# Per-phase semaphore sets of the three decoder stages moved from generated namespaces to a class hierarchy

A Trainium2 kernel in raw Bass, reviewed for correctness before it was run.

## The reference

~~~python
import numpy as np
import jax
import jax.numpy as jnp
def _softmax(x, axis=-1):
    return jax.nn.softmax(x, axis=axis)
def _gelu(x):
    return jax.nn.gelu(x, approximate=True)
def _silu(x):
    return jax.nn.silu(x)
def _sigmoid(x):
    return jax.nn.sigmoid(x)
def _layernorm(x, axis=-1, eps=1e-05):
    m = jnp.mean(x, axis=axis, keepdims=True)
    v = jnp.var(x, axis=axis, keepdims=True)
    return (x - m) / jnp.sqrt(v + eps)
def _scatter_add(tgt, idx, src, axis=0):
    return tgt.at[idx].add(src)
def _segment_sum(src, seg, n):
    return jax.ops.segment_sum(src, seg, n)
kernel_name = 'mk_decoder_preln_d1_seqx_r4_13fee8'
def setup_inputs(seed: int=0):
    np.random.seed(seed)
    _w = jnp.asarray
    def _rec_inputs():
        import jax
        import jax.numpy as jnp
        _rk = jax.random.key(seed)
        x = -0.0002928 + 1 * jax.random.normal(jax.random.fold_in(_rk, 1), (16, 128, 256), jnp.float32)
        _lenS = 128 - jax.random.randint(jax.random.fold_in(_rk, 7), (16,), 0, max(1, 128 // 4) + 1, jnp.int32)
        _lenS2 = 128 - jax.random.randint(jax.random.fold_in(_rk, 8), (16,), 0, max(1, 128 // 4) + 1, jnp.int32)
        _ctx_1024P = jax.random.normal(jax.random.fold_in(_rk, 11), (16, 16, 256), jnp.float32)
        _ctx_1024c = jax.random.dirichlet(jax.random.fold_in(_rk, 511), 0.3 * jnp.ones((16,), jnp.float32), (16, 128))
        _ctx_1024t = jnp.einsum('bsk,bkd->bsd', _ctx_1024c, _ctx_1024P)
        _ctx_1024t = _ctx_1024t * jax.lax.rsqrt(jnp.mean(jnp.square(_ctx_1024t)) + 1e-12) * 0.953939
        ctx_1024 = -1.39393e-06 + 0.999914 * (_ctx_1024t + 0.3 * jax.random.normal(jax.random.fold_in(_rk, 611), (16, 128, 256), jnp.float32))
        return (x, ctx_1024)
    x, ctx_1024 = _rec_inputs()
    def _L0_attn_setup():
        import jax, jax.numpy as jnp
        import numpy as np
        H = 8
        HD = 64
        WIN = 64
        key = jax.random.key(seed)
        k1, k2, k3 = jax.random.split(key, 3)
        B, T, D = (1, 1024, 256)
        inner = H * HD
        x = jax.random.normal(k1, (B, T, D), dtype=jnp.float32)
        Wqkv = jax.random.normal(k2, (D, 3 * inner), dtype=jnp.float32) * D ** (-0.5)
        Wout = jax.random.normal(k3, (inner, D), dtype=jnp.float32) * inner ** (-0.5)
        return {'x': x, 'Wqkv': Wqkv, 'Wout': Wout}
    _L0_attn_all = _L0_attn_setup()
    _L0_attn_in = {k: v for k, v in _L0_attn_all.items() if k in ('Wqkv', 'Wout')}
    del _L0_attn_all
    def _L0_xattn_setup():
        import math
        import jax, jax.numpy as jnp
        import numpy as np
        H = 16
        D_MODEL = 256
        D_K = 64
        D_V = 64
        key = jax.random.key(seed)
        ks = jax.random.split(key, 7)
        b, n = (2, 512)
        scale = 1.0 / math.sqrt(D_MODEL)
        return {'q': jax.random.normal(ks[0], (b, n, D_MODEL), jnp.float32), 'k': jax.random.normal(ks[1], (b, n, D_MODEL), jnp.float32), 'v': jax.random.normal(ks[2], (b, n, D_MODEL), jnp.float32), 'w_q': jax.random.normal(ks[3], (H * D_K, D_MODEL), jnp.float32) * scale, 'w_k': jax.random.normal(ks[4], (H * D_K, D_MODEL), jnp.float32) * scale, 'w_v': jax.random.normal(ks[5], (H * D_V, D_MODEL), jnp.float32) * scale, 'w_o': jax.random.normal(ks[6], (D_MODEL, H * D_V), jnp.float32) * scale}
    _L0_xattn_all = _L0_xattn_setup()
    _L0_xattn_in = {k: v for k, v in _L0_xattn_all.items() if k in ('w_q', 'w_k', 'w_v', 'w_o')}
    del _L0_xattn_all
    def _L0_ffn_setup():
        import jax, jax.numpy as jnp
        import numpy as np
        EPS = 1e-06
        LN_EPS = 1e-05
        def _absmean_core(W):
            gamma = jnp.mean(jnp.abs(W)) + EPS
            Ws = W / gamma
            Wq = jnp.sign(Ws) * jnp.minimum(jnp.round(jnp.abs(Ws)), 1.0)
            return (Wq, gamma)
        @jax.custom_vjp
        def absmean(W):
            return _absmean_core(W)[0]
        def _absmean_fwd(W):
            Wq, gamma = _absmean_core(W)
            return (Wq, gamma)
        def _absmean_bwd(gamma, g):
            return (g / gamma,)
        absmean.defvjp(_absmean_fwd, _absmean_bwd)
        def layernorm(x, w, b, eps=LN_EPS):
            mu = jnp.mean(x, axis=-1, keepdims=True)
            var = jnp.mean((x - mu) ** 2, axis=-1, keepdims=True)
            return (x - mu) * jax.lax.rsqrt(var + eps) * w + b
        key = jax.random.key(seed)
        k1, k2, k3 = jax.random.split(key, 3)
        d, h = (256, 1024)
        B, T = (8, 512)
        return {'x': jax.random.normal(k1, (B, T, d), jnp.float32), 'W_fc': jax.random.normal(k2, (h, d), jnp.float32), 'ln_w': jnp.ones((h,), jnp.float32), 'ln_b': jnp.zeros((h,), jnp.float32), 'W_proj': jax.random.normal(k3, (d, h), jnp.float32)}
    _L0_ffn_all = _L0_ffn_setup()
    _L0_ffn_in = {k: v for k, v in _L0_ffn_all.items() if k in ('W_fc', 'ln_w', 'ln_b', 'W_proj')}
    del _L0_ffn_all
    return {'x': x, 'ctx_1024': ctx_1024, 'L0_attn_Wqkv': _L0_attn_in['Wqkv'], 'L0_attn_Wout': _L0_attn_in['Wout'], 'L0_xattn_w_q': _L0_xattn_in['w_q'], 'L0_xattn_w_k': _L0_xattn_in['w_k'], 'L0_xattn_w_v': _L0_xattn_in['w_v'], 'L0_xattn_w_o': _L0_xattn_in['w_o'], 'L0_ffn_W_fc': _L0_ffn_in['W_fc'], 'L0_ffn_ln_w': _L0_ffn_in['ln_w'], 'L0_ffn_ln_b': _L0_ffn_in['ln_b'], 'L0_ffn_W_proj': _L0_ffn_in['W_proj']}
def reference(x, ctx_1024, L0_attn_Wqkv, L0_attn_Wout, L0_xattn_w_q, L0_xattn_w_k, L0_xattn_w_v, L0_xattn_w_o, L0_ffn_W_fc, L0_ffn_ln_w, L0_ffn_ln_b, L0_ffn_W_proj):
    import jax
    import jax.numpy as jnp
    def _L0_attn_ref(x, Wqkv, Wout):
        import jax, jax.numpy as jnp
        import numpy as np
        H = 8
        HD = 64
        WIN = 64
        B, T, D = x.shape
        scale = HD ** (-0.5)
        half = HD // 2
        qkv = (x @ Wqkv).reshape(B, T, 3, H, HD).transpose(2, 0, 3, 1, 4)
        q, k, v = (qkv[0], qkv[1], qkv[2])
        inv_freq = 1.0 / 10000.0 ** (jnp.arange(0, HD, 2, dtype=jnp.float32) / HD)
        t = jnp.arange(T, dtype=jnp.float32)
        freqs = jnp.outer(t, inv_freq)
        cos = jnp.cos(freqs)[None, None]
        sin = jnp.sin(freqs)[None, None]
        def rope(u):
            u1, u2 = (u[..., :half], u[..., half:])
            return jnp.concatenate([u1 * cos - u2 * sin, u1 * sin + u2 * cos], axis=-1)
        q = rope(q)
        k = rope(k)
        attn = jnp.einsum('bhqd,bhkd->bhqk', q, k) * scale
        i = jnp.arange(T)[:, None]
        j = jnp.arange(T)[None, :]
        mask = (j <= i) & (j > i - WIN)
        attn = jnp.where(mask[None, None], attn, -jnp.inf)
        attn = jax.nn.softmax(attn, axis=-1)
        out = jnp.einsum('bhqk,bhkd->bhqd', attn, v)
        out = out.transpose(0, 2, 1, 3).reshape(B, T, H * HD)
        return out @ Wout
    def _L0_xattn_ref(q, k, v, w_q, w_k, w_v, w_o):
        import math
        import jax, jax.numpy as jnp
        import numpy as np
        H = 16
        D_MODEL = 256
        D_K = 64
        D_V = 64
        b, n, _ = q.shape
        qh = (q @ w_q.T).reshape(b, n, H, D_K).transpose(0, 2, 1, 3)
        kh = (k @ w_k.T).reshape(b, n, H, D_K).transpose(0, 2, 1, 3)
        vh = (v @ w_v.T).reshape(b, n, H, D_V).transpose(0, 2, 1, 3)
        scores = jnp.einsum('bhid,bhjd->bhij', qh, kh) / math.sqrt(D_K)
        causal = jnp.tril(jnp.ones((n, n), dtype=bool))
        scores = jnp.where(causal[None, None], scores, -jnp.inf)
        attn = jax.nn.softmax(scores, axis=-1)
        out = jnp.einsum('bhij,bhjd->bhid', attn, vh)
        out = out.transpose(0, 2, 1, 3).reshape(b, n, H * D_V)
        return out @ w_o.T
    def _L0_ffn_ref(x, W_fc, ln_w, ln_b, W_proj):
        import jax, jax.numpy as jnp
        import numpy as np
        EPS = 1e-06
        LN_EPS = 1e-05
        def _absmean_core(W):
            gamma = jnp.mean(jnp.abs(W)) + EPS
            Ws = W / gamma
            Wq = jnp.sign(Ws) * jnp.minimum(jnp.round(jnp.abs(Ws)), 1.0)
            return (Wq, gamma)
        @jax.custom_vjp
        def absmean(W):
            return _absmean_core(W)[0]
        def _absmean_fwd(W):
            Wq, gamma = _absmean_core(W)
            return (Wq, gamma)
        def _absmean_bwd(gamma, g):
            return (g / gamma,)
        absmean.defvjp(_absmean_fwd, _absmean_bwd)
        def layernorm(x, w, b, eps=LN_EPS):
            mu = jnp.mean(x, axis=-1, keepdims=True)
            var = jnp.mean((x - mu) ** 2, axis=-1, keepdims=True)
            return (x - mu) * jax.lax.rsqrt(var + eps) * w + b
        h = jnp.einsum('btd,hd->bth', x, absmean(W_fc))
        h = jax.nn.gelu(h, approximate=False)
        h = layernorm(h, ln_w, ln_b)
        return jnp.einsum('bth,dh->btd', h, absmean(W_proj))
    x = x + _L0_attn_ref(_layernorm(x, axis=-1), L0_attn_Wqkv, L0_attn_Wout)
    x = x + _L0_xattn_ref(_layernorm(x, axis=-1), ctx_1024, ctx_1024, L0_xattn_w_q, L0_xattn_w_k, L0_xattn_w_v, L0_xattn_w_o)
    x = x + _L0_ffn_ref(_layernorm(x, axis=-1), L0_ffn_W_fc, L0_ffn_ln_w, L0_ffn_ln_b, L0_ffn_W_proj)
    return x
_drawn_inputs = setup_inputs
def setup_inputs(seed=0):
    import zlib
    import numpy as np
    out = dict(_drawn_inputs(seed))
    spreads = {'L0_ffn_ln_w': (1.0, 0.2), 'L0_ffn_ln_b': (0.0, 0.1)}
    factors = {}
    for name, (base, spread) in spreads.items():
        noise = np.random.default_rng([zlib.crc32(name.encode()), seed]).standard_normal(out[name].shape)
        drawn = base * np.exp(spread * noise) if base else spread * noise
        out[name] = jnp.asarray(drawn.astype(out[name].dtype))
    for name, factor in factors.items():
        out[name] = (out[name] * factor).astype(out[name].dtype)
    return out
~~~

## The kernel before

This version passed the check below.

Parts that the change does not touch are left out, as marked.

~~~python
from contextlib import ExitStack
from types import SimpleNamespace
import concourse.bass as bass
from concourse import mybir
F32 = mybir.dt.float32
F32R = mybir.dt.float32r
BF16 = mybir.dt.bfloat16
ALU = mybir.AluOpType
ACT = mybir.ActivationFunctionType
AX_X = mybir.AxisListType.X
P = 128
B, T, D = 16, 128, 256
NB = 2
G = B // NB
GT = NB * T
DC = D // P
HD = 64
H1 = 8
H2 = 16
I1 = H1 * HD
I2 = H2 * HD
F = 1024
FC = F // P
TH = 4
T1 = NB * H1 // TH
T2 = NB * H2 // TH
WP = 8
SCALE = HD ** -0.5
LN_EPS = 1e-5
GAMMA_EPS = 1e-6
def decoder_program(nc, x_d, ctxT_d, wqkv_d, wout_d, wx_d, wfcT_d, wprojT_d, lnw_d, lnb_d, const_d, out_d):
    with ExitStack() as ctx:
        nxt = [nc.sbuf_base + (-nc.sbuf_base) % 32]
        def region(nbytes):
            at = nxt[0]
            nxt[0] = at + nbytes
            return at
        def sb(name, shape, dt=F32, at=None):
            n = 2 if dt == BF16 else 4
            for s in shape[1:]:
                n *= s
            if at is None:
                at = region(n + (-n) % 32)
            return nc.alloc_sbuf_tensor_at(name, shape, dt, offset=at)
        def sem(name):
            return ctx.enter_context(nc.semaphore(name))
        x_sb = sb("x_sb", [P, B, D])
        const = sb("const", [P, 5, P])
        cos_t, sin_t, ident = const[:, 0, :], const[:, 1, :], const[:, 2, :]
        mask_w = sb("mask_w", [P, TH, P], BF16)
        mask_c = sb("mask_c", [P, TH, P], BF16)
        ident_b = sb("ident_b", [P, P], BF16)
        ones_t = sb("ones_t", [P, P])
        lnw_bc = sb("lnw_bc", [P, F])
        lnb_bc = sb("lnb_bc", [P, F])
        xn = sb("xn", [P, NB, D])
        xh = sb("xh", [P, DC, GT], F32R)
        xl = sb("xl", [P, DC, GT], F32R)
        stats = sb("stats", [P, NB, 6])
        mv = sb("mv", [P, NB, 2])
        vareps = sb("vareps", [P, NB])
        rstd = sb("rstd", [P, NB])
        scratch = sb("scratch", [P, 1])
        neghalf = sb("neghalf", [P, NB])
        mx = sb("mx", [P, 4, TH])
        sm = sb("sm", [P, 4, TH])
        rc = sb("rc", [P, 4, TH])
        prob = sb("prob", [P, 4, TH * P])
        probT = sb("probT", [P, 2, TH * P])
        oh = sb("oh", [P, NB, H2 // 2, P], F32R)
        ol = sb("ol", [P, NB, H2 // 2, P], F32R)
        stage = sb("stage", [P, F])
        gstats = sb("gstats", [P, NB, 2, 6])
        gmv = sb("gmv", [P, NB, 2])
        gvareps = sb("gvareps", [P, NB])
        grstd = sb("grstd", [P, NB])
# ... lines 77 to 80 left out
        r_q = region(H2 // 2 * GT * 4)
        qA = sb("qA", [P, 2, 2, GT], at=r_q)
        qB = sb("qB", [P, H2 // 2, GT], at=r_q)
        r_k = region(16384)
        kA = sb("kA", [P, 2, 2, NB, TH, P], at=r_k)
        kB = sb("kB", [P, H2 // 2, NB, 2, P], at=r_k)
        hTh = sb("hTh", [P, NB, FC, P], F32R, at=r_k)
        hTl = sb("hTl", [P, NB, FC, P], F32R, at=r_k + 8192)
        r_v = region(8192)
        vA = sb("vA", [P, NB, I1], at=r_v)
        vB = sb("vB", [P, NB, I2], at=r_v)
        g = sb("g", [P, NB, F], at=r_v)
        r_m = region(8192)
        ropec = sb("ropec", [P, 2, 2, GT], at=r_m)
        ropes = sb("ropes", [P, 2, 2, GT], at=r_m + 4096)
        craw = sb("craw", [P, DC, GT], at=r_m)
        ch = sb("ch", [P, DC, GT], F32R, at=r_m + 2048)
        cl = sb("cl", [P, DC, GT], F32R, at=r_m + 4096)
        r_1 = region(32768)
        w1h = sb("w1h", [P, DC, 3 * I1], F32R, at=r_1)
        w1l = sb("w1l", [P, DC, 3 * I1], F32R, at=r_1 + 12288)
        woh = sb("woh", [P, I1 // P, D], F32R, at=r_1 + 24576)
        wol = sb("wol", [P, I1 // P, D], F32R, at=r_1 + 28672)
        fraw = sb("fraw", [P, 2, DC * F], at=r_1)
        wfc = sb("wfc", [P, DC, F], F32R, at=r_1 + 16384)
        wpj = sb("wpj", [P, FC, D], F32R, at=r_1 + 24576)
        r_2 = region(65536)
        w1raw = sb("w1raw", [P, DC, 3 * I1], at=r_2)
        woraw = sb("woraw", [P, I1 // P, D], at=r_2 + 12288)
        w2 = sb("w2", [P, 2, WP, F], F32R, at=r_2)
        assert nxt[0] <= nc.sbuf_usable_end, nxt[0]
        def ps(name):
            return ctx.enter_context(nc.psum_tensor(name, [P, 512], F32))
        ps_s = [ps("ps_s0"), ps("ps_s1")]
        ps_t = ps("ps_t")
        ps_p = [ps("ps_p0"), ps("ps_p1")]
        ps_o = [ps("ps_o0"), ps("ps_o1")]
        ps_x = ps("ps_x")
        ld_x0, ld_xr, ld_c, ld_w1, ld_wo, ld_ln = (sem(n) for n in ("ld_x0", "ld_xr", "ld_c", "ld_w1", "ld_wo", "ld_ln"))
        ld_w2, ld_ctx, ld_f, st_out = (sem(n) for n in ("ld_w2", "ld_ctx", "ld_f", "st_out"))
        masks_ready, k_zeroed, kB_zeroed, ones_ready = (sem(n) for n in ("masks_ready", "k_zeroed", "kB_zeroed", "ones_ready"))
        w1h_ready, w1l_ready, wo_ready, woh_done = (sem(n) for n in ("w1h_ready", "w1l_ready", "wo_ready", "woh_done"))
        w2_hi, w2_ready = sem("w2_hi"), sem("w2_ready")
        abs_summed, gam_summed, thr_step, tern_neg, tern_ready = (
            sem(n) for n in ("abs_summed", "gam_summed", "thr_step", "tern_neg", "tern_ready"))
        def phase(tag, names):
            return SimpleNamespace(**{n: sem(f"{tag}_{n}") for n in names.split()})
        LN = "stats_done aggr_done vareps_done rstd_ready xn_ready lnt_done xh_ready xl_ready "
        PJ = "pj_ready "
        AT = ("s_ready maxed subbed exped summed rc_ready normed transposed pt_ready av_done oh_ready ol_ready "
              "out_ready resid_done ")
        A = phase("a", LN + PJ + AT + "roped k_step qk_ready")
        A.T, A.U, A.half = T1, 6, T1 // NB
        X = phase("b", LN + PJ + AT + "ch_done cl_ready v_ready q_ready ka_ready kd_ready")
        X.T, X.U, X.half = T2, 12, T2 // NB
        A.v_ready = sem("a_v_ready")
        C = phase("c", LN + PJ + "g_ready gstats_done gaggr_done gvareps_done grstd_ready gscaled gn_ready "
                  "gt_ready hh_ready hl_ready out_ready resid_done")
        C.U = 4
        def bcast(ap, n):
            return ap.unsqueeze(2).to_broadcast([P, ap.shape[1], n])
        def f32(ap):
            return ap.bitcast(F32)
        def wait_if(engine, semaphore, value):
            if not isinstance(value, int) or value > 0:
                engine.wait_ge(semaphore, value)
        block = ctx.enter_context(nc.Block())
        @block.sync
        def _(sp):
            x_v = x_d.rearrange("(b t) d -> t b d", t=T)
            sp.dma_start(x_sb[:, 0:NB, :], x_v[:, 0:NB, :]).then_inc(ld_x0, 16)
            sp.dma_start(w1raw[:, :, :], wqkv_d.rearrange("(c p) n -> p c n", p=P)).then_inc(ld_w1, 16)
            sp.dma_start(const[:, :, :], const_d.rearrange("p (k n) -> p k n", k=5)).then_inc(ld_c, 16)
            sp.dma_start(woraw[:, :, :], wout_d.rearrange("(c p) n -> p c n", p=P)).then_inc(ld_wo, 16)
            sp.dma_start(x_sb[:, NB:B, :], x_v[:, NB:B, :]).then_inc(ld_xr, 16)
            sp.dma_start(lnw_bc[:, :], lnw_d.partition_broadcast(P)).then_inc(ld_ln, 16)
            sp.dma_start(lnb_bc[:, :], lnb_d.partition_broadcast(P)).then_inc(ld_ln, 16)
            def w2_load(i):
                wait_if(sp, w2_ready, i)
                sp.dma_start(stage[:, :], wx_d[bass.ds(i, 1), :, :].rearrange("a p n -> p (a n)")).then_inc(ld_w2, 16)
            w2_load(0)
            with sp.Fori(1, WP) as i:
                w2_load(i)
            ctx_v = ctxT_d.rearrange("(c p) n -> p c n", p=P)
            def ctx_load(n):
                wait_if(sp, X.cl_ready, n)
                sp.dma_start(craw[:, :, :], ctx_v[:, :, bass.ds(n * GT, GT)]).then_inc(ld_ctx, 16)
            sp.wait_ge(A.qk_ready, 4 * G)
            ctx_load(0)
            sp.wait_ge(A.out_ready, NB * G)
            sp.dma_start(fraw[:, 0, :].rearrange("p (c n) -> p c n", c=DC),
                         wfcT_d.rearrange("(c p) n -> p c n", p=P)).then_inc(ld_f, 16)
            sp.dma_start(fraw[:, 1, :].rearrange("p (c n) -> p c n", c=FC),
                         wprojT_d.rearrange("(c p) n -> p c n", p=P)).then_inc(ld_f, 16)
            with sp.Fori(1, G) as n:
                ctx_load(n)
            out_v = out_d.rearrange("(b t) d -> t b d", t=T)
            with sp.Fori(0, G) as i:
                sp.wait_ge(C.resid_done, i + 1)
                sp.dma_start(out_v[:, bass.ds(NB * i, NB), :], x_sb[:, bass.ds(NB * i, NB), :]).then_inc(st_out, 16)
            sp.wait_ge(st_out, 16 * G)
        @block.tensor
        def _(pe):
            mm = nc.tensor.matmul
            def product(out, lh, ll, rh, rl, first, last):
                mm(out, lh, rh, start=first, stop=False)
                mm(out, lh, rl, start=False, stop=False)
                return mm(out, ll, rh, start=False, stop=last)
            def ln_transposes(ph, n):
                pe.wait_ge(ph.xn_ready, n + 1)
                for b in range(NB):
                    for c in range(DC):
                        last = nc.tensor.transpose(ps_x[:, c * GT + b * T:c * GT + (b + 1) * T],
                                                   xn[:, b, c * P:(c + 1) * P], ident)
                last.then_inc(ph.lnt_done, 1)
            def unit_bank(freed, n, u):
                done, per_group, count = freed[u]
                wait_if(pe, done, n * per_group + count)
                return ps_p[u % 2]
            a_freed = [(A.roped, 4, 0), (A.v_ready, 2, 0), (A.roped, 4, 1), (A.roped, 4, 2), (A.roped, 4, 3),
                       (A.v_ready, 2, 1)]
            x_freed = [(X.v_ready, 4, 0), (X.v_ready, 4, 0), (X.v_ready, 4, 1), (X.v_ready, 4, 2),
                       (X.q_ready, 4, 1), (X.q_ready, 4, 2), (X.q_ready, 4, 3), (X.q_ready, 4, 4),
                       (X.ka_ready, 2, 1), (X.ka_ready, 2, 2), (X.kd_ready, 2, 1), (X.kd_ready, 2, 2)]
            c_freed = [(C.g_ready, 4, 0), (C.g_ready, 4, 0), (C.g_ready, 4, 1), (C.g_ready, 4, 2)]
            def tr(ph, i, t):
                pe.wait_ge(ph.normed, i * ph.T + t + 1)
                wait_if(pe, ph.pt_ready, i * ph.T + t)
                for h in range(TH):
                    last = nc.tensor.transpose(ps_t[:, h * P:(h + 1) * P],
                                               prob[:, t % 4, h * P:(h + 1) * P], ident)
                last.then_inc(ph.transposed, 1)
            def av(ph, i, t, v):
                pe.wait_ge(ph.pt_ready, i * ph.T + t + 1)
                wait_if(pe, ph.ol_ready, i * ph.T + max(t - 1, 0))
                b, q = t // ph.half, t % ph.half
                for h in range(TH):
                    head, col = q * TH + h, (h // 2) * P
                    last = mm(ps_o[t % 2][HD * (h % 2):HD * (h % 2 + 1), col:col + P],
                              v[:, b, head * HD:(head + 1) * HD], probT[:, t % 2, h * P:(h + 1) * P],
                              start=True, stop=True)
                last.then_inc(ph.av_done, 1)
            def project_out(ph, i, b, wh, wl, nj):
                pe.wait_ge(ph.ol_ready, i * ph.T + (b + 1) * ph.half)
                for j in range(nj):
                    last = product(ps_x[:, b * D:(b + 1) * D], oh[:, b, j, :], ol[:, b, j, :], wh(j), wl(j),
                                   j == 0, j == nj - 1)
                last.then_inc(ph.out_ready, 1)
            def a_lnt(n):
                if not isinstance(n, int) or n >= 2:
                    wait_if(pe, A.resid_done, n - 1)
                ln_transposes(A, n)
            def a_qk(n, c, u):
                bank = unit_bank(a_freed, n, u)
                pe.wait_ge(A.xl_ready, n + 1)
                for ab in range(2):
                    col = (2 * c + ab) * P
                    for d in range(DC):
                        last = product(bank[:, ab * GT:(ab + 1) * GT], w1h[:, d, col:col + P], w1l[:, d, col:col + P],
                                       xh[:, d, :], xl[:, d, :], d == 0, d == DC - 1)
                last.then_inc(A.pj_ready, 1)
            def a_v(n, b, u):
                bank = unit_bank(a_freed, n, u)
                for d in range(DC):
                    last = product(bank[:, :], xh[:, d, b * T:(b + 1) * T], xl[:, d, b * T:(b + 1) * T],
                                   w1h[:, d, 2 * I1:], w1l[:, d, 2 * I1:], d == 0, d == DC - 1)
                last.then_inc(A.pj_ready, 1)
            def a_s(i, t):
                b, hg = t // A.half, t % A.half
                wait_if(pe, A.subbed, i * T1 + max(t - 1, 0))
                pe.wait_ge(A.qk_ready, 4 * i + 4)
                mm(ps_s[t % 2][:, :], ident_b[:, :], mask_w[:, :, :], start=True, stop=False)
                for ab in range(2):
                    last = mm(ps_s[t % 2][:, :], qA[:, hg, ab, b * T:(b + 1) * T], kA[:, hg, ab, b, :, :],
                              start=False, stop=ab == 1)
                last.then_inc(A.s_ready, 1)
            def a_out(i, b):
                project_out(A, i, b, lambda j: woh[:, j, :], lambda j: wol[:, j, :], I1 // P)
# ... lines 259 to 269 left out
            def a_step(i, n):
# ... lines 271 to 281 left out
                tr(A, i, 1)
                pe.wait_ge(A.v_ready, NB * i + NB)
                av(A, i, 0, vA)
                if n is not None:
# ... lines 286 to 294 left out
                if n is not None:
                    a_v(n, 1, 5)
                    pe.wait_ge(A.xl_ready, n + 1)
                a_out(i, 0)
                a_out(i, 1)
# ... lines 300 to 305 left out
            def b_lnt(n):
                if isinstance(n, int) and n == 0:
                    pe.wait_ge(A.resid_done, G)
                else:
                    wait_if(pe, X.resid_done, n - 1)
                ln_transposes(X, n)
            def b_pairs(n, c, u, base, src_h, src_l, ready):
                bank = unit_bank(x_freed, n, u)
                pe.wait_ge(ready, n + 1)
                for s in range(2):
                    col = (2 * c + s) * P
                    for d in range(DC):
                        last = product(bank[:, s * GT:(s + 1) * GT], wx(0, base + d, col, col + P),
                                       wx(1, base + d, col, col + P), src_h[:, d, :], src_l[:, d, :],
                                       d == 0, d == DC - 1)
                last.then_inc(X.pj_ready, 1)
            def b_q(n, c, u):
                b_pairs(n, c, u, 0, xh, xl, X.xl_ready)
            def b_k(n, c, u):
                b_pairs(n, c, u, 2, ch, cl, X.cl_ready)
            def b_v(n, b, s, u):
                bank = unit_bank(x_freed, n, u)
                pe.wait_ge(X.cl_ready, n + 1)
                for d in range(DC):
                    last = product(bank[:, :], ch[:, d, b * T:(b + 1) * T], cl[:, d, b * T:(b + 1) * T],
                                   wx(0, 4 + d, s * 512, s * 512 + 512), wx(1, 4 + d, s * 512, s * 512 + 512),
                                   d == 0, d == DC - 1)
                last.then_inc(X.pj_ready, 1)
            def b_s(i, t):
                b, q = t // X.half, t % X.half
                wait_if(pe, X.subbed, i * T2 + max(t - 1, 0))
                pe.wait_ge(X.q_ready, 4 * i + 4)
                pe.wait_ge(X.ka_ready, 2 * i + 2)
                pe.wait_ge(X.kd_ready, 2 * i + 2)
                mm(ps_s[t % 2][:, :], ident_b[:, :], mask_c[:, :, :], start=True, stop=False)
                for s in range(2):
                    pair = 2 * q + s
                    last = mm(ps_s[t % 2][:, s * 2 * P:(s + 1) * 2 * P], qB[:, pair, b * T:(b + 1) * T],
                              kB[:, pair, b, :, :], start=False, stop=s == 1)
                last.then_inc(X.s_ready, 1)
            def b_out(i, b):
                project_out(X, i, b, lambda j: wx(0, 6 + j // 4, j % 4 * D, j % 4 * D + D),
# ... lines 348 to 362 left out
            def b_step(i, n):
# ... lines 364 to 367 left out
                else:
                    pe.wait_ge(X.resid_done, G - 1)
                    gamma_total()
                b_s(i, 2)
                b_s(i, 3)
                pe.wait_ge(X.v_ready, 4 * i + 4)
                for t in range(4):
                    tr(X, i, t)
# ... lines 376 to 390 left out
                if n is not None:
                    b_q(n, 2, 4)
                    b_q(n, 3, 5)
                    pe.wait_ge(X.xl_ready, n + 1)
                else:
                    pe.wait_ge(thr_step, 1)
# ... lines 397 to 413 left out
            def c_fc(n, b, s):
                u = 2 * b + s
                bank = unit_bank(c_freed, n, u)
                pe.wait_ge(C.xl_ready, n + 1)
                for d in range(DC):
                    w = wfc[:, d, s * 512:(s + 1) * 512]
                    mm(bank[:, :], xh[:, d, b * T:(b + 1) * T], w, start=d == 0, stop=False)
                    last = mm(bank[:, :], xl[:, d, b * T:(b + 1) * T], w, start=False, stop=d == DC - 1)
                last.then_inc(C.pj_ready, 1)
            def c_tr(i, b):
                pe.wait_ge(C.gn_ready, NB * i + b + 1)
                wait_if(pe, C.hl_ready, 2 * (NB * i + b))
                for j in range(FC):
                    last = nc.tensor.transpose(ps_s[j // 4][:, j % 4 * P:(j % 4 + 1) * P],
                                               g[:, b, j * P:(j + 1) * P], ident)
                last.then_inc(C.gt_ready, 1)
            def c_out(i, b):
                pe.wait_ge(C.hl_ready, 2 * (NB * i + b + 1))
                wait_if(pe, C.resid_done, i)
                for j in range(FC):
                    mm(ps_o[0][:, b * D:(b + 1) * D], hTh[:, b, j, :], wpj[:, j, :], start=j == 0, stop=False)
                    last = mm(ps_o[0][:, b * D:(b + 1) * D], hTl[:, b, j, :], wpj[:, j, :], start=False, stop=j == FC - 1)
                last.then_inc(C.out_ready, 1)
            def c_lnt(n):
                if isinstance(n, int) and n == 0:
                    pe.wait_ge(X.resid_done, G)
                else:
                    wait_if(pe, C.xl_ready, n)
                ln_transposes(C, n)
            c_lnt(0)
# ... lines 444 to 465 left out
        def _(act):
            def copy(out, in_):
                return nc.scalar.activation(out, in_, ACT.Copy)
            def x_hi(ph, n):
                act.wait_ge(ph.lnt_done, n + 1)
                wait_if(act, ph.pj_ready, n * ph.U)
                copy(xh[:, :, :], ps_x[:, :].rearrange("p (c n) -> p c n", c=DC)).then_inc(ph.xh_ready, 1)
            def exp(ph, i, t):
                act.wait_ge(ph.subbed, i * ph.T + t + 1)
                nc.scalar.activation(prob[:, t % 4, :], prob[:, t % 4, :], ACT.Exp, scale=SCALE).then_inc(ph.exped, 1)
            def pt_copy(ph, i, t):
                act.wait_ge(ph.transposed, i * ph.T + t + 1)
                wait_if(act, ph.av_done, i * ph.T + max(t - 1, 0))
                copy(probT[:, t % 2, :], ps_t[:, :]).then_inc(ph.pt_ready, 1)
            def o_hi(ph, i, t):
                b, q = t // ph.half, t % ph.half
                act.wait_ge(ph.av_done, i * ph.T + t + 1)
                wait_if(act, ph.out_ready, NB * i)
                copy(oh[:, b, 2 * q:2 * q + 2, :],
                     ps_o[t % 2][:, 0:2 * P].rearrange("p (j n) -> p j n", j=2)
                     ).then_inc(ph.oh_ready, 1)
            def a_v(n, b, u):
                act.wait_ge(A.pj_ready, n * A.U + u + 1)
                if not (isinstance(n, int) and n == 0):
                    act.wait_ge(A.av_done, (n - 1) * T1 + (b + 1) * A.half)
                copy(vA[:, b, :], ps_p[u % 2][:, :]).then_inc(A.v_ready, 1)
            act.wait_ge(ld_w1, 16)
            copy(w1h[:, :, :], w1raw[:, :, :]).then_inc(w1h_ready, 1)
# ... lines 494 to 519 left out
            def ctx_hi(n):
                act.wait_ge(ld_ctx, 16 * (n + 1))
                wait_if(act, X.pj_ready, n * X.U)
                copy(ch[:, :, :], craw[:, :, :]).then_inc(X.ch_done, 1)
            def b_v(n, b, s, u):
                act.wait_ge(X.pj_ready, n * X.U + u + 1)
                if isinstance(n, int) and n == 0:
                    act.wait_ge(A.av_done, T1 * G)
                else:
                    act.wait_ge(X.av_done, (n - 1) * T2 + (b + 1) * X.half)
                copy(vB[:, b, s * 512:(s + 1) * 512], ps_p[u % 2][:, :]).then_inc(X.v_ready, 1)
            def b_q(n, c, u):
                act.wait_ge(X.pj_ready, n * X.U + u + 1)
                wait_if(act, X.s_ready, n * T2)
                copy(qB[:, 2 * c:2 * c + 2, :], ps_p[u % 2][:, :].rearrange("p (j n) -> p j n", j=2)
                     ).then_inc(X.q_ready, 1)
            def b_k(n, c, u):
                act.wait_ge(X.pj_ready, n * X.U + u + 1)
                wait_if(act, X.s_ready, n * T2)
                for h in range(2):
                    r = slice(HD * h, HD * h + HD)
                    last = copy(kB[r, 2 * c:2 * c + 2, :, h, :],
                                ps_p[u % 2][r, :].rearrange("p (j b n) -> p j b n", j=2, b=NB))
                last.then_inc(X.ka_ready, 1)
            ctx_hi(0)
            x_hi(X, 0)
# ... lines 546 to 605 left out
            def c_gelu(n, b):
                for s in range(2):
                    u = 2 * b + s
                    act.wait_ge(C.pj_ready, n * C.U + u + 1)
                    if isinstance(n, int) and n == 0:
                        act.wait_ge(X.av_done, T2 * G)
                    else:
                        act.wait_ge(C.gt_ready, NB * (n - 1) + b + 1)
                    nc.scalar.activation(g[:, b, s * 512:(s + 1) * 512], ps_p[u % 2][:, :], ACT.Gelu
                                         ).then_inc(C.g_ready, 1)
            def c_hi(i, b):
                act.wait_ge(C.gt_ready, NB * i + b + 1)
                act.wait_ge(C.out_ready, max(i - 1, 0) * NB + b + 1 if isinstance(i, int) else (i - 1) * NB + b + 1
                            ) if not (isinstance(i, int) and i == 0) else act.wait_ge(X.s_ready, T2 * G)
                for s in range(2):
                    copy(hTh[:, b, 4 * s:4 * s + 4, :], ps_s[s][:, :].rearrange("p (j n) -> p j n", j=4)
                         ).then_inc(C.hh_ready, 1)
            x_hi(C, 0)
            c_gelu(0, 0)
# ... lines 625 to 639 left out
        def _(dve):
            tt = nc.vector.tensor_tensor
            def x_stats(ph, n):
                for b in range(NB):
                    last = nc.vector.bn_stats(stats[:, b, :], x_sb[:, n * NB + b, :] if isinstance(n, int)
                                              else x_sb[:, bass.ds(n * NB + b, 1), :].rearrange("p a d -> p (a d)"))
                last.then_inc(ph.stats_done, 1)
                dve.wait_ge(ph.stats_done, n + 1)
                nc.vector.memset(scratch[:, :], 0.0)
                for b in range(NB):
                    last = nc.vector.bn_aggr(mv[:, b, :], stats[:, b, :])
                last.then_inc(ph.aggr_done, 1)
                dve.wait_ge(ph.aggr_done, n + 1)
                nc.vector.tensor_scalar(vareps[:, :], mv[:, :, 1], LN_EPS, None, ALU.add).then_inc(ph.vareps_done, 1)
            def x_norm(ph, n):
                dve.wait_ge(ph.rstd_ready, n + 1)
                wait_if(dve, ph.lnt_done, n)
                for b in range(NB):
                    last = nc.vector.tensor_scalar(
                        xn[:, b, :], x_sb[:, n * NB + b, :] if isinstance(n, int)
                        else x_sb[:, bass.ds(n * NB + b, 1), :].rearrange("p a d -> p (a d)"),
                        mv[:, b, 0:1], rstd[:, b:b + 1], ALU.subtract, ALU.mult)
                last.then_inc(ph.xn_ready, 1)
            def x_lo(ph, n):
                dve.wait_ge(ph.xh_ready, n + 1)
                tt(xl[:, :, :], ps_x[:, :].rearrange("p (c n) -> p c n", c=DC), f32(xh[:, :, :]), ALU.subtract
                   ).then_inc(ph.xl_ready, 1)
            def max_sub(ph, i, t):
                dve.wait_ge(ph.s_ready, i * ph.T + t + 1)
                s = ps_s[t % 2][:, :].rearrange("p (h k) -> p h k", h=TH)
                nc.vector.reduce_max(mx[:, t % 4, :], s, AX_X).then_inc(ph.maxed, 1)
                dve.wait_ge(ph.maxed, i * ph.T + t + 1)
                if t >= 4:
                    dve.wait_ge(ph.transposed, i * ph.T + t - 3)
                elif not (isinstance(i, int) and i == 0):
                    dve.wait_ge(ph.transposed, (i - 1) * ph.T + ph.T - 3 + t)
                tt(prob[:, t % 4, :].rearrange("p (h k) -> p h k", h=TH), s, bcast(mx[:, t % 4, :], P), ALU.subtract
                   ).then_inc(ph.subbed, 1)
            def row_sum(ph, i, t):
                dve.wait_ge(ph.exped, i * ph.T + t + 1)
                nc.vector.reduce_sum(sm[:, t % 4, :], prob[:, t % 4, :].rearrange("p (h k) -> p h k", h=TH), AX_X
                                     ).then_inc(ph.summed, 1)
                dve.wait_ge(ph.summed, i * ph.T + t + 1)
                nc.vector.reciprocal(rc[:, t % 4, :], sm[:, t % 4, :]).then_inc(ph.rc_ready, 1)
            def o_lo(ph, i, t):
                b, q = t // ph.half, t % ph.half
                dve.wait_ge(ph.oh_ready, i * ph.T + t + 1)
                tt(ol[:, b, 2 * q:2 * q + 2, :],
                   ps_o[t % 2][:, 0:2 * P].rearrange("p (j n) -> p j n", j=2),
                   f32(oh[:, b, 2 * q:2 * q + 2, :]), ALU.subtract).then_inc(ph.ol_ready, 1)
            def resid(ph, i, bank):
                dve.wait_ge(ph.out_ready, NB * i + NB)
                xs = x_sb[:, bass.ds(NB * i, NB), :]
                tt(xs, bank[:, :].rearrange("p (b d) -> p b d", b=NB), xs, ALU.add).then_inc(ph.resid_done, 1)
            def a_rope(n, c, u):
                dve.wait_ge(A.pj_ready, n * A.U + u + 1)
                if c >= 2:
                    wait_if(dve, A.qk_ready, n * 4 + c - 1)
                else:
                    wait_if(dve, A.qk_ready, n * 4)
                bank = ps_p[u % 2][:, :].rearrange("p (a n) -> p a n", n=P)
                for dst, tab in ((ropec, cos_t), (ropes, sin_t)):
                    last = tt(dst[:, c % 2, :, :].rearrange("p a (b n) -> p (a b) n", n=P), bank,
                              tab.unsqueeze(1).to_broadcast([P, 4, P]), ALU.mult)
                last.then_inc(A.roped, 1)
            dve.wait_ge(ld_x0, 16)
            x_stats(A, 0)
# ... lines 707 to 750 left out
            def b_k(n, c, u):
                dve.wait_ge(X.pj_ready, n * X.U + u + 1)
                wait_if(dve, X.s_ready, n * T2)
                for h in range(2):
                    r = slice(HD * h, HD * h + HD)
                    last = nc.vector.tensor_copy(kB[r, 2 * c:2 * c + 2, :, h, :],
                                                 ps_p[u % 2][r, :].rearrange("p (j b n) -> p j b n", j=2, b=NB))
                last.then_inc(X.kd_ready, 1)
            dve.wait_ge(A.resid_done, G)
            x_stats(X, 0)
            x_norm(X, 0)
            dve.wait_ge(A.s_ready, T1 * G)
            nc.vector.memset(kB[0:HD, :, :, 1, :].rearrange("p j b n -> p (j b) n"), 0.0).then_inc(kB_zeroed, 1)
            x_lo(X, 0)
# ... lines 765 to 821 left out
            def g_stats(n, b):
                dve.wait_ge(C.g_ready, 2 * (NB * n + b + 1))
                for s in range(2):
                    last = nc.vector.bn_stats(gstats[:, b, s, :], g[:, b, s * 512:(s + 1) * 512])
                last.then_inc(C.gstats_done, 1)
                dve.wait_ge(C.gstats_done, NB * n + b + 1)
                nc.vector.memset(scratch[:, :], 0.0)
                nc.vector.bn_aggr(gmv[:, b, :], gstats[:, b, :, :].rearrange("p s k -> p (s k)")).then_inc(C.gaggr_done, 1)
                dve.wait_ge(C.gaggr_done, NB * n + b + 1)
                nc.vector.tensor_scalar(gvareps[:, b:b + 1], gmv[:, b, 1:2], LN_EPS, None, ALU.add
                                        ).then_inc(C.gvareps_done, 1)
            def g_norm(n, b):
                nc.vector.scalar_tensor_tensor(out=g[:, b, :], in0=g[:, b, :], scalar=gmv[:, b, 0:1],
                                               in1=lnw_bc[:, :], op0=ALU.subtract, op1=ALU.mult).then_inc(C.gscaled, 1)
                dve.wait_ge(C.gscaled, NB * n + b + 1)
                dve.wait_ge(C.grstd_ready, NB * n + b + 1)
                nc.vector.scalar_tensor_tensor(out=g[:, b, :], in0=g[:, b, :], scalar=grstd[:, b:b + 1],
                                               in1=lnb_bc[:, :], op0=ALU.mult, op1=ALU.add).then_inc(C.gn_ready, 1)
            def h_lo(i, b):
                for s in range(2):
                    dve.wait_ge(C.hh_ready, 2 * (NB * i + b) + s + 1)
                    tt(hTl[:, b, 4 * s:4 * s + 4, :], ps_s[s][:, :].rearrange("p (j n) -> p j n", j=4),
                       f32(hTh[:, b, 4 * s:4 * s + 4, :]), ALU.subtract).then_inc(C.hl_ready, 1)
            dve.wait_ge(X.resid_done, G)
            dve.wait_ge(ld_ln, 32)
            x_stats(C, 0)
# ... lines 848 to 872 left out
        def _(pool):
            tt = nc.gpsimd.tensor_tensor
            def x_rstd(ph, n):
                pool.wait_ge(ph.vareps_done, n + 1)
                tt(rstd[:, :], vareps[:, :], neghalf[:, :], ALU.pow).then_inc(ph.rstd_ready, 1)
            def p_norm(ph, i, t):
                pool.wait_ge(ph.rc_ready, i * ph.T + t + 1)
                p = prob[:, t % 4, :].rearrange("p (h k) -> p h k", h=TH)
                tt(p, p, bcast(rc[:, t % 4, :], P), ALU.mult).then_inc(ph.normed, 1)
            def a_rotate(n, c):
                pool.wait_ge(A.roped, 4 * n + c + 1)
                if not (isinstance(n, int) and n == 0):
                    wait_if(pool, A.s_ready, n * T1)
                mc, ms = ropec[:, c % 2, :, :], ropes[:, c % 2, :, :]
                for ab, op in ((0, ALU.subtract), (1, ALU.add)):
                    if c < 2:
                        last = tt(qA[:, c, ab, :], mc[:, ab, :], ms[:, 1 - ab, :], op)
                    else:
                        for h in range(TH):
                            m = TH * ab + h
                            if m:
                                wait_if(pool, A.k_step, 14 * n + 7 * (c - 2) + m)
                            else:
                                wait_if(pool, A.qk_ready, 4 * n + c)
                            r = slice(32 * h, 32 * h + 32)
                            last = tt(kA[r, c - 2, ab, :, h, :],
                                      ropec[r, c % 2, ab, :].rearrange("p (b n) -> p b n", b=NB),
                                      ropes[r, c % 2, 1 - ab, :].rearrange("p (b n) -> p b n", b=NB), op)
                            if m < 2 * TH - 1:
                                last.then_inc(A.k_step, 1)
                last.then_inc(A.qk_ready, 1)
                if c == 3:
                    pool.wait_ge(A.qk_ready, 4 * n + 4)
            def w2_split(i):
                pool.wait_ge(ld_w2, 16 * (i + 1))
# ... lines 908 to 943 left out
            def ctx_split(n):
                wait_if(pool, X.pj_ready, n * X.U)
                pool.wait_ge(X.ch_done, n + 1)
                tt(cl[:, :, :], craw[:, :, :], f32(ch[:, :, :]), ALU.subtract).then_inc(X.cl_ready, 1)
            x_rstd(X, 0)
            pool.wait_ge(w2_ready, WP)
            pool.wait_ge(X.rstd_ready, 1)
            pool.wait_ge(A.s_ready, T1 * G)
            nc.gpsimd.memset(kB[HD:P, :, :, 0, :].rearrange("p j b n -> p (j b) n"), 0.0).then_inc(kB_zeroed, 1)
            pool.wait_ge(kB_zeroed, 2)
# ... lines 954 to 965 left out
            def g_rstd(n, b):
                pool.wait_ge(C.gvareps_done, NB * n + b + 1)
                tt(grstd[:, b:b + 1], gvareps[:, b:b + 1], neghalf[:, 0:1], ALU.pow).then_inc(C.grstd_ready, 1)
            x_rstd(C, 0)
            g_rstd(0, 0)
# ... lines 971 to 975 left out
def _constants():
# ... lines 977 to 979 left out
    cos, sin = np.tile(np.cos(ang), (TH, 1)), np.tile(np.sin(ang), (TH, 1))
# ... lines 981 to 984 left out
def kernel(x, ctx_1024, L0_attn_Wqkv, L0_attn_Wout, L0_xattn_w_q, L0_xattn_w_k, L0_xattn_w_v, L0_xattn_w_o,
# ... lines 986 to 1008 left out
    aps = [nc.dram_tensor(k, v.shape, mybir.dt.from_np(v.dtype), kind="ExternalInput").ap() for k, v in arrays.items()]
    out = nc.dram_tensor("out", (B * T, D), F32, kind="ExternalOutput").ap()
# ... lines 1011 to 1014 left out
~~~

## The change

The three stages of the decoder layer (self-attention, cross-attention, FFN) each own a set of semaphores and a few trip constants. The change replaces the string-driven `phase(tag, names)` helper and its `SimpleNamespace` objects with explicit classes. `Phase` holds what every stage shares, `AttentionPhase` adds the attention pipeline, and `SelfPhase`, `CrossPhase` and `FfnPhase` add each stage's own semaphores. Tile and unit counts become constructor arguments, so the engine programs keep reading `A`, `X` and `C` as before.

~~~diff
--- before.py
+++ after.py
@@ -1,6 +1,5 @@
 from contextlib import ExitStack
-from types import SimpleNamespace
 import concourse.bass as bass
 from concourse import mybir
 F32 = mybir.dt.float32
 F32R = mybir.dt.float32r
@@ -27,8 +26,67 @@
 WP = 8
 SCALE = HD ** -0.5
 LN_EPS = 1e-5
 GAMMA_EPS = 1e-6
+class Phase:
+    def __init__(self, sem, tag, units, tiles=0):
+        self.U = units
+        self.T = tiles
+        self.half = tiles // NB
+        self.stats_done = sem(tag + "_stats_done")
+        self.aggr_done = sem(tag + "_aggr_done")
+        self.vareps_done = sem(tag + "_vareps_done")
+        self.rstd_ready = sem(tag + "_rstd_ready")
+        self.xn_ready = sem(tag + "_xn_ready")
+        self.lnt_done = sem(tag + "_lnt_done")
+        self.xh_ready = sem(tag + "_xh_ready")
+        self.xl_ready = sem(tag + "_xl_ready")
+        self.pj_ready = sem(tag + "_pj_ready")
+        self.out_ready = sem(tag + "_out_ready")
+        self.resid_done = sem(tag + "_resid_done")
+class AttentionPhase(Phase):
+    def __init__(self, sem, tag, units, tiles):
+        super().__init__(sem, tag, units, tiles)
+        self.s_ready = sem(tag + "_s_ready")
+        self.maxed = sem(tag + "_maxed")
+        self.subbed = sem(tag + "_subbed")
+        self.exped = sem(tag + "_exped")
+        self.summed = sem(tag + "_summed")
+        self.rc_ready = sem(tag + "_rc_ready")
+        self.normed = sem(tag + "_normed")
+        self.transposed = sem(tag + "_transposed")
+        self.pt_ready = sem(tag + "_pt_ready")
+        self.av_done = sem(tag + "_av_done")
+        self.oh_ready = sem(tag + "_oh_ready")
+        self.ol_ready = sem(tag + "_ol_ready")
+        self.v_ready = sem(tag + "_v_ready")
+class SelfPhase(AttentionPhase):
+    def __init__(self, sem, tag, units, tiles):
+        super().__init__(sem, tag, units, tiles)
+        self.roped = sem(tag + "_roped")
+        self.k_step = sem(tag + "_k_step")
+        self.qk_ready = sem(tag + "_qk_ready")
+class CrossPhase(AttentionPhase):
+    def __init__(self, sem, tag, units, tiles):
+        super().__init__(sem, tag, units, tiles)
+        self.ch_done = sem(tag + "_ch_done")
+        self.cl_ready = sem(tag + "_cl_ready")
+        self.q_ready = sem(tag + "_q_ready")
+        self.ka_ready = sem(tag + "_ka_ready")
+        self.kd_ready = sem(tag + "_kd_ready")
+class FfnPhase(Phase):
+    def __init__(self, sem, tag, units):
+        super().__init__(sem, tag, units)
+        self.g_ready = sem(tag + "_g_ready")
+        self.gstats_done = sem(tag + "_gstats_done")
+        self.gaggr_done = sem(tag + "_gaggr_done")
+        self.gvareps_done = sem(tag + "_gvareps_done")
+        self.grstd_ready = sem(tag + "_grstd_ready")
+        self.gscaled = sem(tag + "_gscaled")
+        self.gn_ready = sem(tag + "_gn_ready")
+        self.gt_ready = sem(tag + "_gt_ready")
+        self.hh_ready = sem(tag + "_hh_ready")
+        self.hl_ready = sem(tag + "_hl_ready")
 def decoder_program(nc, x_d, ctxT_d, wqkv_d, wout_d, wx_d, wfcT_d, wprojT_d, lnw_d, lnb_d, const_d, out_d):
     with ExitStack() as ctx:
         nxt = [nc.sbuf_base + (-nc.sbuf_base) % 32]
         def region(nbytes):
@@ -122,22 +180,11 @@
         w1h_ready, w1l_ready, wo_ready, woh_done = (sem(n) for n in ("w1h_ready", "w1l_ready", "wo_ready", "woh_done"))
         w2_hi, w2_ready = sem("w2_hi"), sem("w2_ready")
         abs_summed, gam_summed, thr_step, tern_neg, tern_ready = (
             sem(n) for n in ("abs_summed", "gam_summed", "thr_step", "tern_neg", "tern_ready"))
-        def phase(tag, names):
-            return SimpleNamespace(**{n: sem(f"{tag}_{n}") for n in names.split()})
-        LN = "stats_done aggr_done vareps_done rstd_ready xn_ready lnt_done xh_ready xl_ready "
-        PJ = "pj_ready "
-        AT = ("s_ready maxed subbed exped summed rc_ready normed transposed pt_ready av_done oh_ready ol_ready "
-              "out_ready resid_done ")
-        A = phase("a", LN + PJ + AT + "roped k_step qk_ready")
-        A.T, A.U, A.half = T1, 6, T1 // NB
-        X = phase("b", LN + PJ + AT + "ch_done cl_ready v_ready q_ready ka_ready kd_ready")
-        X.T, X.U, X.half = T2, 12, T2 // NB
-        A.v_ready = sem("a_v_ready")
-        C = phase("c", LN + PJ + "g_ready gstats_done gaggr_done gvareps_done grstd_ready gscaled gn_ready "
-                  "gt_ready hh_ready hl_ready out_ready resid_done")
-        C.U = 4
+        A = SelfPhase(sem, "a", 6, T1)
+        X = CrossPhase(sem, "b", 12, T2)
+        C = FfnPhase(sem, "c", 4)
         def bcast(ap, n):
             return ap.unsqueeze(2).to_broadcast([P, ap.shape[1], n])
         def f32(ap):
             return ap.bitcast(F32)
~~~

## The check

The check is the build for the chip, then a run in the instruction-level simulator with its race detector on. The run must end, and the outputs must be finite and agree with the reference within bounds. The ways it can end:

A. it passes
B. a data race: two accesses to the same memory (SBUF, PSUM or DRAM) that nothing orders, a PSUM bank conflict among them
C. a semaphore race: a wait that different increments can meet, or an increment or clear that is not ordered with a wait and can change what the wait sees
D. deadlock or hang: instructions wait on each other for ever, whether the build finds the cycle, the simulator stops, or the run times out
E. NaN or inf turns up in an output or on the way
F. wrong values: finite, but they differ from the reference by more than the check allows
G. a read of memory that was never written or still holds another tile's data, or an access out of bounds
H. the build refuses the kernel: no space, an operand or instruction that the hardware rules do not allow, or a check of the builder such as low-precision accumulation
I. the chip stops the program with an error

## The review, before the run

The diff touches no engine instruction, buffer, PSUM bank or wait expression. What can break is a missing or aliased semaphore, a wrong `U`, `T` or `half`, a name lookup, or the semaphore count.

**Semaphore sets, old against new.**
- Old `A` had 8 from `LN`, `pj_ready`, 14 from `AT`, then `roped k_step qk_ready`, and `v_ready` added separately. That is 27. New `SelfPhase` has 11 from `Phase` (the 8, `pj_ready`, `out_ready`, `resid_done`), 13 from `AttentionPhase` and 3 of its own, also 27. `out_ready` and `resid_done` moved to the base, and `v_ready` moved into the attention class.
- Old `X` had 8 + 1 + 14 + 6 = 29, with `v_ready` among the six. New `CrossPhase` has 11 + 13 + 5 = 29.
- Old `C` had 8 + 1 + 12 = 21. New `FfnPhase` has 11 + 10 = 21.

**Aliasing.** Each attribute is assigned from its own `sem(tag + "_...")` call with the matching suffix. A duplicated suffix would make two semaphores share a name, and a mismatched one would only mislabel. Read line by line, every suffix equals its attribute and none repeats along an inheritance chain. Tags `"a"`, `"b"`, `"c"` keep the stages' names apart, and each attribute has its own `sem` call, so no wait can be met by another stage's increment. Each subclass calls `super().__init__` once, so no semaphore is allocated twice.

**Trip constants.** This is the place that deserves the least trust, because the arguments are positional: `Phase.__init__(self, sem, tag, units, tiles=0)`.
- `SelfPhase(sem, "a", 6, T1)` gives `U = 6` and `T = 2*8//4 = 4`, so `half = 2`. `a_freed` has six entries, and `a_v` on ACT waits `n * A.U + u + 1` with `u` up to 5. A swap would give U=4, T=6 and break `pj_ready` counts from the second group on; it is not swapped.
- `CrossPhase(sem, "b", 12, T2)` gives `U = 12`, `T = 2*16//4 = 8`, `half = 4`. `x_freed` has twelve entries. `b_s` uses `t // X.half` with `t` in 0..7, so `b` is 0 or 1.
- `FfnPhase(sem, "c", 4)` gives `U = 4`. `c_freed` has four entries and `u = 2*b + s` ends at 3. `T` and `half` are now 0 where they did not exist. The shared helpers given `C` (`x_stats`, `x_norm`, `x_lo`, `x_hi`, `ln_transposes`, `x_rstd`) use only `ph.U` or no constant, and `resid` uses `NB`.

**Cross-stage waits.** `pe.wait_ge(A.resid_done, G)`, `act.wait_ge(A.av_done, T1 * G)` and `act.wait_ge(X.s_ready, T2 * G)` still name attributes that exist. Sync's `A.qk_ready`, `A.out_ready`, `X.cl_ready` and `C.resid_done` exist too.

**Names and scope.** `NB` is defined above the classes. `T1` and `T2` are module constants. The removed `phase` and `SimpleNamespace` have no other use in the visible text, and an omitted use is unlikely. `sem` is passed in as the closure that enters the context, so lifetimes still end with the `ExitStack`.

**Semaphore budget.** There are 25 stand-alone semaphores plus 27 + 29 + 21, which is 102 before and after. The Trainium skill's overview page gives 256 per NeuronCore. Only allocation order changes, and no visible code depends on a semaphore's number.

**Memory and PSUM.** The `sb` regions, their overlays and the eight banks (`ps_s` ×2, `ps_t`, `ps_p` ×2, `ps_o` ×2, `ps_x`) are unchanged. Orderings such as `wait_if(pe, ph.pt_ready, i * ph.T + t)` evaluate to the same numbers, so races, bank sharing and uninitialised reads are as in the version that passed.

**Numerics.** Constants, dtypes and the order of operations are untouched.

Chances: A 97%, B 0.4%, C 0.4%, D 0.7%, E 0.1%, F 0.4%, G 0.2%, H 0.7%, I 0.1%.

Forecast: A.

## The result

The version passed the check.

## Which parts matter

Each of these was run through the same check:

- the change without its part at lines 2 to 2 (from `from types import SimpleNamespace`) of the kernel before: passed the check

## Why

The edit replaces only the code that builds `A`, `X` and `C`. Every wait, increment and operand in the engine programs keeps its text, so the question is whether each attribute still resolves to its own semaphore and each constant to its old value. The passing run agrees with the reading below.

**Completeness of the sets.** The old `A` had 8 names from `LN`, 1 from `PJ`, 14 from `AT`, 3 in the extra string and `A.v_ready = sem("a_v_ready")`, which is 27. The new class chain gives 11 + 13 + 3 = 27. For `X` it is 8 + 1 + 14 + 6 = 29 against 11 + 13 + 5 = 29. For `C` it is 8 + 1 + 12 = 21 against 11 + 10 = 21. A dropped line would raise an attribute error when the engine program that uses it is built (not run).

**One semaphore per attribute.** The old dictionary comprehension tied the attribute and the semaphore name to the same string. The new code writes each twice, as in `self.ka_ready = sem(tag + "_ka_ready")`. Every suffix matches its attribute and none repeats along a chain. A wrong suffix that duplicated another would ask for two semaphores of one name, and what the builder does then is not shown.

**Positional constants.** The signature is `def __init__(self, sem, tag, units, tiles=0)`.
- `SelfPhase(sem, "a", 6, T1)` gives `U` 6, `T` 2·8/4 = 4 and `half` 2, as `A.T, A.U, A.half = T1, 6, T1 // NB` did.
- `CrossPhase(sem, "b", 12, T2)` gives 12, 8 and 4.
- `FfnPhase(sem, "c", 4)` gives `U` 4.

Swapping the two numbers for `A` would give `U` 4, `T` 6 and `half` 3. Then `b, hg = t // A.half, t % A.half` at t = 2 yields b = 0 and hg = 2, outside the two entries of `qA = sb("qA", [P, 2, 2, GT], at=r_q)`, already in the first group. Waits such as `act.wait_ge(A.pj_ready, n * A.U + u + 1)` would also be too low from the second group on (not run).

**`T` and `half` on `C`.** They are now 0 where they were absent. The visible helpers that receive `C` read `ph.U` or no constant: `x_hi` waits on `n * ph.U`, and `x_stats`, `x_norm`, `x_lo` and `ln_transposes` read none of `U`, `T` and `half`. A helper that did read `ph.T` with `C` would formerly have failed at build time and would now silently count with 0. No visible line does this.

**The import.** The variant that keeps `from types import SimpleNamespace` passed, and so did the full change. Together they show that the import's removal has no effect on the check.

**Budget.** There are 25 + 27 + 29 + 21 = 102 semaphores in the printed code before and after. What changes is the order of allocation, for example of `a_v_ready`, which was formerly allocated after all of `X`'s.

The evidence does not settle whether a different allocation order could matter elsewhere. No variant isolates one class or one constructor argument, so the passing result covers them only as a whole.

## On a chip

No chip run is shown. By the code, the edit changes no visible engine instruction and only the order in which semaphores are allocated, so it should add no chip risk of its own. The pass says nothing new about timing, or about how closely the simulator matches the chip.

## The review in hindsight

The forecast was right. The deciding step was the set-by-set count, 27, 29 and 21 on both sides, joined to the check that "every suffix equals its attribute and none repeats along an inheritance chain". With the constants worked out as 6/4/2, 12/8/4 and 4, that left every wait with its old value and its own semaphore.

One statement is too mild. The review said a swap of the positional arguments would "break `pj_ready` counts from the second group on". By the code it would go wrong earlier (not run). With `half` 3, tile t = 2 in `a_s` gives hg = 2, past the second entry of `qA`, in the first group. This does not touch the forecast, since the arguments are not swapped.

The remark that an omitted use of `SimpleNamespace` was unlikely was a guess, and the passing run bears it out.

## What to carry to other kernels

When a refactor rebuilds the objects that hold semaphores, count the names per object on both sides, and compare each attribute with its name string once they are written separately. Evaluate every positional constant with real numbers and follow it into one index and one wait. Look also for attributes that were absent before and now have a default, because a use that used to fail at build time may then count with that default. Sum the semaphores against the 256 that the Trainium skill's overview gives for a NeuronCore, and allow for those that the runtime reserves.
